# Two-slot residual tile stored without the output bias, which GpSimd adds later on the reloaded shared-expert rows

A Trainium2 kernel in raw Bass, reviewed for correctness before it was run.

## The reference

~~~python
import numpy as np
import jax
import jax.numpy as jnp
def _softmax(x, axis=-1):
    return jax.nn.softmax(x, axis=axis)
def _gelu(x):
    return jax.nn.gelu(x, approximate=True)
def _silu(x):
    return jax.nn.silu(x)
def _sigmoid(x):
    return jax.nn.sigmoid(x)
def _layernorm(x, axis=-1, eps=1e-05):
    m = jnp.mean(x, axis=axis, keepdims=True)
    v = jnp.var(x, axis=axis, keepdims=True)
    return (x - m) / jnp.sqrt(v + eps)
def _scatter_add(tgt, idx, src, axis=0):
    return tgt.at[idx].add(src)
def _segment_sum(src, seg, n):
    return jax.ops.segment_sum(src, seg, n)
kernel_name = 'mk_xattn_ffn_d1_seqx_r4_84614f'
def setup_inputs(seed: int=0):
    np.random.seed(seed)
    _w = jnp.asarray
    def _rec_inputs():
        import jax
        import jax.numpy as jnp
        _rk = jax.random.key(seed)
        x = 7.22e-05 + 1 * jax.random.normal(jax.random.fold_in(_rk, 1), (8, 512, 512), jnp.float32)
        _lenS = 512 - jax.random.randint(jax.random.fold_in(_rk, 7), (8,), 0, max(1, 512 // 4) + 1, jnp.int32)
        _lenS2 = 64 - jax.random.randint(jax.random.fold_in(_rk, 8), (8,), 0, max(1, 64 // 4) + 1, jnp.int32)
        _ctx_512P = jax.random.normal(jax.random.fold_in(_rk, 11), (8, 16, 128), jnp.float32)
        _ctx_512c = jax.random.dirichlet(jax.random.fold_in(_rk, 511), 0.3 * jnp.ones((16,), jnp.float32), (8, 64))
        _ctx_512t = jnp.einsum('bsk,bkd->bsd', _ctx_512c, _ctx_512P)
        _ctx_512t = _ctx_512t * jax.lax.rsqrt(jnp.mean(jnp.square(_ctx_512t)) + 1e-12) * 0.953939
        ctx_512 = -0.000514642 + 1.00011 * (_ctx_512t + 0.3 * jax.random.normal(jax.random.fold_in(_rk, 611), (8, 64, 128), jnp.float32))
        return (x, ctx_512)
    x, ctx_512 = _rec_inputs()
    def _L0_xattn_setup():
        import jax, jax.numpy as jnp
        import numpy as np
        B, S, H, NH, L = (2, 512, 512, 16, 128)
        HD = H // NH
        key = jax.random.key(seed)
        k1, k2, k3, k4, k5 = jax.random.split(key, 5)
        scale = 0.02
        return {'q': jax.random.normal(k1, (B, S, H), dtype=jnp.float32), 'latent_kv': jax.random.normal(k2, (B, S, L), dtype=jnp.float32), 'Wq': jax.random.normal(k3, (H, H), dtype=jnp.float32) * scale, 'Wkv_expand': jax.random.normal(k4, (2 * H, L), dtype=jnp.float32) * scale, 'Wout': jax.random.normal(k5, (H, H), dtype=jnp.float32) * scale}
    _L0_xattn_all = _L0_xattn_setup()
    _L0_xattn_in = {k: v for k, v in _L0_xattn_all.items() if k in ('Wq', 'Wkv_expand', 'Wout')}
    del _L0_xattn_all
    def _L0_ffn_setup():
        import jax, jax.numpy as jnp
        import numpy as np
        H = 512
        E = 8
        K = 2
        I = 256
        NS = 1
        B, S = (2, 512)
        key = jax.random.key(seed)
        ks = jax.random.split(key, 12)
        std = 0.02
        return {'hidden_states': jax.random.normal(ks[0], (B, S, H), dtype=jnp.float32), 'router_w': jax.random.normal(ks[1], (E, H), dtype=jnp.float32) * std, 'wg': jax.random.normal(ks[2], (E, H, I), dtype=jnp.float32) * std, 'wu': jax.random.normal(ks[3], (E, H, I), dtype=jnp.float32) * std, 'wd': jax.random.normal(ks[4], (E, I, H), dtype=jnp.float32) * std, 'sg_w': jax.random.normal(ks[5], (H, I * NS), dtype=jnp.float32) * std, 'sg_b': jnp.zeros((I * NS,), dtype=jnp.float32), 'su_w': jax.random.normal(ks[6], (H, I * NS), dtype=jnp.float32) * std, 'su_b': jnp.zeros((I * NS,), dtype=jnp.float32), 'sd_w': jax.random.normal(ks[7], (I * NS, H), dtype=jnp.float32) * std, 'sd_b': jnp.zeros((H,), dtype=jnp.float32)}
    _L0_ffn_all = _L0_ffn_setup()
    _L0_ffn_in = {k: v for k, v in _L0_ffn_all.items() if k in ('router_w', 'wg', 'wu', 'wd', 'sg_w', 'sg_b', 'su_w', 'su_b', 'sd_w', 'sd_b')}
    del _L0_ffn_all
    return {'x': x, 'ctx_512': ctx_512, 'L0_xattn_Wq': _L0_xattn_in['Wq'], 'L0_xattn_Wkv_expand': _L0_xattn_in['Wkv_expand'], 'L0_xattn_Wout': _L0_xattn_in['Wout'], 'L0_ffn_router_w': _L0_ffn_in['router_w'], 'L0_ffn_wg': _L0_ffn_in['wg'], 'L0_ffn_wu': _L0_ffn_in['wu'], 'L0_ffn_wd': _L0_ffn_in['wd'], 'L0_ffn_sg_w': _L0_ffn_in['sg_w'], 'L0_ffn_sg_b': _L0_ffn_in['sg_b'], 'L0_ffn_su_w': _L0_ffn_in['su_w'], 'L0_ffn_su_b': _L0_ffn_in['su_b'], 'L0_ffn_sd_w': _L0_ffn_in['sd_w'], 'L0_ffn_sd_b': _L0_ffn_in['sd_b']}
def reference(x, ctx_512, L0_xattn_Wq, L0_xattn_Wkv_expand, L0_xattn_Wout, L0_ffn_router_w, L0_ffn_wg, L0_ffn_wu, L0_ffn_wd, L0_ffn_sg_w, L0_ffn_sg_b, L0_ffn_su_w, L0_ffn_su_b, L0_ffn_sd_w, L0_ffn_sd_b):
    import jax
    import jax.numpy as jnp
    def _L0_xattn_ref(q, latent_kv, Wq, Wkv_expand, Wout):
        import jax, jax.numpy as jnp
        import numpy as np
        B, S, H, NH, L = (2, 512, 512, 16, 128)
        HD = H // NH
        b, sq, _ = q.shape
        sk = latent_kv.shape[1]
        qp = q @ Wq.T
        kv = latent_kv @ Wkv_expand.T
        k, v = jnp.split(kv, 2, axis=-1)
        qh = qp.reshape(b, sq, NH, HD).transpose(0, 2, 1, 3)
        kh = k.reshape(b, sk, NH, HD).transpose(0, 2, 1, 3)
        vh = v.reshape(b, sk, NH, HD).transpose(0, 2, 1, 3)
        inv_sqrt_d = 1.0 / jnp.sqrt(jnp.float32(HD))
        scores = jnp.einsum('bhqd,bhkd->bhqk', qh, kh) * inv_sqrt_d
        causal = jnp.tril(jnp.ones((sq, sk), dtype=bool))
        scores = jnp.where(causal, scores, jnp.finfo(scores.dtype).min)
        attn = jax.nn.softmax(scores, axis=-1)
        out = jnp.einsum('bhqk,bhkd->bhqd', attn, vh)
        out = out.transpose(0, 2, 1, 3).reshape(b, sq, H)
        return out @ Wout.T
    def _L0_ffn_ref(hidden_states, router_w, wg, wu, wd, sg_w, sg_b, su_w, su_b, sd_w, sd_b):
        import jax, jax.numpy as jnp
        import numpy as np
        H = 512
        E = 8
        K = 2
        I = 256
        NS = 1
        B, S = (2, 512)
        x = hidden_states.reshape(-1, H)
        T = x.shape[0]
        logits = x @ router_w.T
        scores, top_idx = jax.lax.top_k(logits, K)
        comb = jnp.zeros((T, E), dtype=x.dtype).at[jnp.arange(T)[:, None], top_idx].set(scores)
        g = jnp.einsum('td,edi->eti', x, wg)
        u = jnp.einsum('td,edi->eti', x, wu)
        h = jax.nn.silu(g) * u
        y = jnp.einsum('eti,eid->etd', h, wd)
        moe_out = jnp.einsum('etd,te->td', y, comb)
        se = jax.nn.silu(x @ sg_w + sg_b) * (x @ su_w + su_b) @ sd_w + sd_b
        out = (moe_out + se).reshape(hidden_states.shape)
        return out
    x = x + _L0_xattn_ref(_layernorm(x, axis=-1), ctx_512, L0_xattn_Wq, L0_xattn_Wkv_expand, L0_xattn_Wout)
    x = x + _L0_ffn_ref(_layernorm(x, axis=-1), L0_ffn_router_w, L0_ffn_wg, L0_ffn_wu, L0_ffn_wd, L0_ffn_sg_w, L0_ffn_sg_b, L0_ffn_su_w, L0_ffn_su_b, L0_ffn_sd_w, L0_ffn_sd_b)
    return x
_drawn_inputs = setup_inputs
def setup_inputs(seed=0):
    import zlib
    import numpy as np
    out = dict(_drawn_inputs(seed))
    spreads = {'L0_ffn_sg_b': (0.0, 0.8), 'L0_ffn_su_b': (0.0, 0.8), 'L0_ffn_sd_b': (0.0, 0.1)}
    factors = {'L0_xattn_Wq': 23.894}
    for name, (base, spread) in spreads.items():
        noise = np.random.default_rng([zlib.crc32(name.encode()), seed]).standard_normal(out[name].shape)
        drawn = base * np.exp(spread * noise) if base else spread * noise
        out[name] = jnp.asarray(drawn.astype(out[name].dtype))
    for name, factor in factors.items():
        out[name] = (out[name] * factor).astype(out[name].dtype)
    return out
~~~

## The kernel before

This version passed the check below.

Parts that the change does not touch are left out, as marked.

~~~python
import concourse.bass as bass
from concourse import mybir
from contextlib import ExitStack
F32 = mybir.dt.float32
F16 = mybir.dt.float16
I32 = mybir.dt.int32
U32 = mybir.dt.uint32
ALU = mybir.AluOpType
ACT = mybir.ActivationFunctionType
AX = mybir.AxisListType
P = 128
B, S, H = 8, 512, 512
NH, HD = 16, 32
SK, L = 64, 128
E, I = 8, 256
C = H // P
CI = I // P
PAIRS = NH // 2
HPC = P // HD
TPB = S // P
T = B * S // P
TOKENS = T * P
SLOTS = 2 * T + E - 1
VW = HD + 1
ROW = H + E
Y_RING = 4
ADD_BEHIND = 6
LAG = 6
ROUTE_AT = 10
HOT_AT = ROUTE_AT + 7
ENTRIES = T + SLOTS
EPS = 1e-5
BIG = 3.4e38
MASKED = -3.0e38
FAR = 8192.0
TINY = 2.0 ** -50
SCALE = float(HD) ** -0.5
GU = C * 2 * I
WE = GU + CI * H
PIECE = 512
PIECES = WE // PIECE
SHARED_PIECES = ((0, 1), (2, 3, 4), (5,))
EXPERT_PARTS = ((0, GU // 2), (GU // 2, GU // 2), (GU, WE - GU))
W_UP = 2.0 ** 14
X_UP = 2.0 ** 11
P_UP = 2.0 ** 14
KV_UP = 2.0 ** 6
Q_DOWN = 2.0 ** -20
XW = 1.0 / (X_UP * W_UP)
M_CTX, M_WK, M_WV, M_WQ, M_WO, M_R, M_GU, M_DOWN, M_BIAS = range(9)
N_MAG = 9
GROUPS = ((M_CTX, M_WO), (M_WO, M_GU), (M_GU, N_MAG))
MAGS = M_WO
MAG_BANK = (6, 4, 5)
VALUE_GROUPS = ((0, 6, 2), (6, 0, 2), (2, 6, 1), (3, 6, 1), (4, 6, 1), (5, 6, 1))
VALUE_PARTS = 2 * len(VALUE_GROUPS)
(S_K, S_V, S_EXP, S_X1, S_GU, S_HID, S_BASE, S_R, S_TMP, S_TMP2) = range(10)
N_SC = 10
def xattn_moe(nc, x, ctxT, wqT, wkT, wvT, woT, routerT, experts, shared, sh_b, sd_b, out):
    xn_dram = nc.dram_tensor("normed_tokens", [TOKENS, ROW], F32, kind="Internal").ap()
    xT_dram = nc.dram_tensor("normed_turned", [TOKENS, 2 * H], F16, kind="Internal").ap()
    mag_dram = nc.dram_tensor("magnitudes", [E * P * 3], F32, kind="Internal").ap()
    stack = ExitStack()
    with stack:
        def sb(name, shape, dt=F32):
            return stack.enter_context(nc.sbuf_tensor(name, shape, dt))
        def sem(name):
            return stack.enter_context(nc.semaphore(name))
# ... lines 69 to 92 left out
        sh_bias = sb("sh_bias", [P, 4])
        sd_bias = sb("sd_bias", [P, H])
        ident16 = sb("ident16", [P, P], mybir.dt.bfloat16)
        too_late = sb("too_late", [P, SK], mybir.dt.bfloat16)
# ... lines 97 to 107 left out
        epow = sb("epow", [P, E, 2])
        einv = sb("einv", [P, E, 2])
        esc = sb("esc", [P, E, 2])
        x_in = sb("x_in", [P, 4, ROW])
        xn1 = sb("xn1", [P, H])
        xn1T = sb("xn1T", [P, 2, C, P], F16)
        qT = sb("qT", [P, 2, C, P], F16)
        probs = sb("probs", [P, NH, SK])
        probsT = sb("probsT", [P, 2, PAIRS, P], F16)
        attn = sb("attn", [P, NH, HD])
        attnT = sb("attnT", [P, 2, C, P], F16)
        xy = sb("xy", [P, 2, H])
        x1, base = xy[:, 0, :], xy[:, 1, :]
        xn2 = sb("xn2", [P, 2, ROW])
        xn2T = sb("xn2T", [P, 2, C, P], F16)
        silu_g = sb("silu_g", [P, I])
        hid = sb("hid", [P, I])
        hidT = sb("hidT", [P, 4, 2, CI, P], F16)
        xn2p = sb("xn2p", [P, 2, H], F16)
        hid_parts = xn2p[:, :, :].rearrange("p r (v i) -> p r v i", v=2)
        tabs = sb("tabs", [P, 4 * SLOTS])
        piece = sb("piece", [P, PIECE])
        mag_rows = sb("mag_rows", [P, P * 3])
        stats = sb("stats", [P, 2, 6])
        moments = sb("moments", [P, 2, 2])
        rstd = sb("rstd", [P, 2, 3])
        recip = sb("recip", [P, NH])
        head_max = sb("head_max", [P, NH])
# ... lines 136 to 138 left out
        TE = T * E
# ... lines 140 to 143 left out
        te = dict(t=T, e=E)
        xn2_flat = xn2[:, :, :].rearrange("p a h -> p (a h)")
        tri = xn1[:, 0:P]
        ones_pp = xn1[:, P:2 * P]
# ... lines 148 to 151 left out
        QUADS = T // 4
# ... lines 153 to 159 left out
        SE = SLOTS * E
# ... lines 161 to 175 left out
        GATE_BANK, UP_BANK, DOWN_BANK, XG_BANK, RANK_BANK, HOT_BANK, LAST_BANK = (5, 7), (2, 3), (0, 1), (4, 6), 4, 6, 4
        GU_BANK, HT_BANK = GATE_BANK, UP_BANK
        y = w_q[:, :, :].rearrange("p v w -> p (v w)").bitcast(F32).rearrange("p (r w) -> p r w", r=Y_RING)
        attn_flat = attn[:, :, :].rearrange("p h d -> p (h d)")
        y_w = sb("y_w", [P, 4, 1])
        y_w_terms = sb("y_w_terms", [P, E])
        psum = stack.enter_context(nc.psum_tensor("psum", [P, 8, 512], F32))
# ... lines 183 to 186 left out
        waits_met = sem("waits_met")
        ctx_in, wq_in, wo_in, wsh_in, bias_in = [sem(n) for n in ("ctx_in", "wq_in", "wo_in", "wsh_in", "bias_in")]
        const_made, const_ready, kv_zeroed = sem("const_made"), sem("const_ready"), sem("kv_zeroed")
        mags_ready, mags_turned, diag_ready, mags_spread, maxima_read, scale_chain, scales_ready = [sem(n) for n in (
# ... lines 191 to 197 left out
        xa_loaded = [sem(f"xa_loaded{i}") for i in range(2)]
        xr_loaded = [sem(f"xr_loaded{i}") for i in range(2)]
        ln_chain = [sem("ln1_chain"), sem("ln2_chain")]
        ln_var = [sem("ln1_var"), sem("ln2_var")]
        ln_eps = [sem("ln1_eps"), sem("ln2_eps")]
        ln_pow = [sem("ln1_pow"), sem("ln2_pow")]
        ln_rstd = [sem("ln1_rstd"), sem("ln2_rstd")]
        xn1_ready, xn1T_mm, xn1T_hi, xn1T_ready, q_mm, qT_hi, qT_ready = [sem(n) for n in (
            "xn1_ready", "xn1T_mm", "xn1T_hi", "xn1T_ready", "q_mm", "qT_hi", "qT_ready")]
        scores_mm, max_ready, shifted, probs_ready = [sem(n) for n in ("scores_mm", "max_ready", "shifted", "probs_ready")]
        probsT_mm, probsT_hi, probsT_ready, av_mm, recip_ready, attn_ready = [sem(n) for n in (
            "probsT_mm", "probsT_hi", "probsT_ready", "av_mm", "recip_ready", "attn_ready")]
        attnT_mm, attnT_hi, attnT_ready, proj_mm, x1_ready, x1b_ready = [sem(n) for n in (
            "attnT_mm", "attnT_hi", "attnT_ready", "proj_mm", "x1_ready", "x1b_ready")]
        xn2_ready, xn2_hi, xn2_parts, xn2_turned, xT_stored, router_mm, logits_ready, logits_stored, base_stored = [
            sem(n) for n in ("xn2_ready", "xn2_hi", "xn2_parts", "xn2_turned", "xT_stored", "router_mm",
                             "logits_ready", "logits_stored", "base_stored")]
        xn2_stored = [sem(f"xn2_stored{i}") for i in range(2)]
        terms_ready = sem("terms_ready")
        sums_ready, wq_scale_ready = sem("sums_ready"), sem("wq_scale_ready")
        route_const, route_chain, both_ready, rank_mm = [sem(n) for n in (
            "route_const", "route_chain", "both_ready", "rank_mm")]
        hot_ready, hot_used = sem("hot_ready"), sem("hot_used")
        gather_ready, add_ready, experts_ready, tables_ready = [sem(n) for n in (
            "gather_ready", "add_ready", "experts_ready", "tables_ready")]
        adds_ready, add_turn = sem("adds_ready"), sem("add_turn")
        y_added = [sem(f"y_added{i}") for i in range(2)]
        gathered = [sem(f"gathered{i}") for i in range(4)]
        shared_in = [sem(f"shared_in{i}") for i in range(4)]
        base_back = [sem(f"base_back{i}") for i in range(Y_RING)]
        y_stored = [sem(f"y_stored{i}") for i in range(Y_RING)]
        xg_mm, xgT_hi, xgT_ready, gate_mm, up_mm, silu_ready, hid_ready, hidT_hi, hidT_ready = [
            sem(n) for n in ("xg_mm", "xgT_hi", "xgT_ready", "gate_mm", "up_mm", "silu_ready", "hid_ready", "hidT_hi", "hidT_ready")]
# ... lines 231 to 238 left out
        def wait(eng, semaphore, value):
            if not isinstance(value, int) or value > 0:
                eng.wait_ge(semaphore, value)
        def plain(eng):
            eng.sem_inc(waits_met, 1)
        def over_tiles(eng, step, entry):
            for b in range(3):
                for j in range(TPB):
                    step(b, j)
            with eng.Fori(3, B) as b:
                for j in range(TPB):
                    step(b, j)
            for tile in range(T, T + LAG):
                step(tile // TPB, tile % TPB)
                if tile > T:
                    entry(2 * (tile - T) - 2)
# ... lines 255 to 270 left out
        def raw_piece(e, k):
            return exp_raw[:, bass.ds(e * WE + k * PIECE, PIECE)]
        def split_piece(e, v, k):
            return w_exp[:, bass.ds(e, 1), v, k * PIECE:(k + 1) * PIECE].rearrange("p o w -> p (o w)")
        def value_parts(v, n):
            first, at, k = VALUE_GROUPS[n]
# ... lines 277 to 282 left out
        def _(sp):
            def load_x(tile, j):
                wait(sp, xn1_ready, tile - 1)
                sp.dma_start(x_in[:, j % 2, 0:H], x[bass.ds(tile * P, P), :]).then_inc(xa_loaded[j % 2], 16)
            def load_again(tile, j):
                wait(sp, x1_ready, tile - 1)
                sp.dma_start(x_in[:, 2 + j % 2, 0:H], x[bass.ds(tile * P, P), :]).then_inc(xr_loaded[j % 2], 16)
            def load_expert(e, n):
                start, size = EXPERT_PARTS[n]
                wait(sp, expert_in, 16 * (3 * e + n))
                sp.dma_start(exp_raw[:, bass.ds(e * WE + start, size)],
                             experts[:, bass.ds(e, 1), start:start + size].rearrange("p o w -> p (o w)")
                             ).then_inc(expert_in, 16)
            def to_dram(e):
                sp.wait_ge(e_mags, 3 * (e + 1))
                sp.dma_start(mag_dram[bass.ds(e * P * 3, P * 3)].rearrange("(p n) -> p n", n=3), emag[:, :]
                             ).then_inc(e_mags_stored, 16)
            def from_dram(e):
                sp.wait_ge(e_mags_stored, 16 * (e + 1))
                sp.dma_start(mag_rows[:, :], mag_dram[bass.ds(e * P * 3, P * 3)].partition_broadcast(P)
                             ).then_inc(e_mags_back, 16)
            def step(b, j):
                tile = TPB * b + j
                t3, t5, t6 = tile - 3, tile - 5, tile - 6
                if j == 0 and found(b - 2) is not None:
                    from_dram(b - 2)
                if live(tile + 1) and not (isinstance(b, int) and (b, j) == (0, 0)):
                    load_x(tile + 1, j + 1)
                if live(t3):
                    load_again(t3, j + 1)
                if isinstance(tile, int) and tile == T + 1:
                    load_shared(0)
                if live(t6):
                    sp.wait_ge(xn2_turned, 16 * (t6 + 1))
                    sp.dma_start(xT_dram[bass.ds(t6 * P, P), :], xn2T[:, :, :, :].rearrange("p v c q -> p (v c q)")
                                 ).then_inc(xT_stored, 16)
                if live(t5):
                    sp.wait_ge(x1b_ready, t5 + 1)
                    sp.dma_start(out[bass.ds(t5 * P, P), :], base).then_inc(base_stored, 16)
                e = found(b)
                if j >= 2 and e is not None:
                    load_expert(e, j - 2)
                if j == 0 and found(b - 1) is not None:
                    load_expert(b - 1, 2)
                if j == 3 and found(b - 1) is not None:
                    to_dram(b - 1)
                if isinstance(tile, int) and tile == T + 1:
                    load_shared(1)
                if live(t5):
                    sp.wait_ge(xn2_ready, t5 + 1)
                    sp.dma_start(xn_dram[bass.ds(t5 * P, P), 0:H], xn2[:, (j + 1) % 2, 0:H]
                                 ).then_inc(xn2_stored[(j + 1) % 2], 16)
                if live(t5):
                    sp.wait_ge(xn2_parts, t5 + 1)
                    wait(sp, router_mm, t5)
                    wait(sp, xT_stored, 16 * t5)
                    plain(sp)
                    sp.dma_start_transpose(xn2T[:, :, :, :].rearrange("p v c q -> p (v c) q"),
                                           xn2p[:, :, :].rearrange("p v h -> p (v h)")).then_inc(xn2_turned, 16)
                if live(t6):
                    sp.wait_ge(logits_ready, t6 + 1)
                    sp.dma_start(xn_dram[bass.ds(t6 * P, P), H:ROW],
                                 logits[:, bass.ds(t6, 1), :].rearrange("p o e -> p (o e)")).then_inc(logits_stored, 16)
            def load_shared(n):
                if n >= 4:
                    sp.wait_ge(up_mm, n - 3)
                else:
                    sp.wait_ge((q_mm, scores_mm, av_mm, av_mm)[n], T)
                sp.wait_ge(xT_stored, 16 * (n + 1))
                sp.dma_start(xgT[n % 4].rearrange("p v c q -> p (v c q)"), xT_dram[n * P:(n + 1) * P, :]
                             ).then_inc(shared_in[n % 4], 16)
            def load_base(n):
                if n >= Y_RING:
                    sp.wait_ge(y_stored[n % Y_RING], 16 * (n // Y_RING))
                sp.wait_ge(base_stored, 16 * (n + 1))
                sp.dma_start(y[:, n % Y_RING, :], out[n * P:(n + 1) * P, :]).then_inc(base_back[n % Y_RING], 16)
            def store_shared(n):
                sp.wait_ge(y_ready, n + 1)
                sp.dma_start(out[n * P:(n + 1) * P, :], y[:, n % Y_RING, :]).then_inc(y_stored[n % Y_RING], 16)
            def entry(n):
                if 0 <= n - 4 < T:
                    store_shared(n - 4)
                if 0 <= n - 1 < T:
                    load_base(n - 1)
                if n + 3 < T:
                    load_shared(n + 3)
            load_x(0, 0)
# ... lines 370 to 377 left out
            sp.dma_start(sh_raw, shared).then_inc(wsh_in, 16)
            sp.dma_start(sh_bias[:, :], sh_b).then_inc(bias_in, 16)
            sp.dma_start(sd_bias[:, :], sd_b.partition_broadcast(P)).then_inc(bias_in, 16)
            for b in range(3):
                for j in range(TPB):
                    step(b, j)
            sp.wait_ge(wsh_split, 7)
# ... lines 385 to 388 left out
            with sp.Fori(3, B - 1) as b:
                for j in range(TPB):
                    step(b, j)
            for j in range(TPB):
                step(B - 1, j)
            for tile in range(T, T + LAG):
                step(tile // TPB, tile % TPB)
                if tile == T + 2:
                    load_shared(2)
# ... lines 398 to 421 left out
        def _(pool):
# ... lines 423 to 439 left out
            def inv_std(which, tile):
                pool.wait_ge(ln_var[which], tile + 1)
                wait(pool, (xn1_ready, xn2_ready)[which], tile)
                plain(pool)
                pool.tensor_scalar(rstd[:, which, 0:1], moments[:, which, 1:2], EPS, (1.0, X_UP ** -2)[which], ALU.add,
# ... lines 445 to 450 left out
                pool.tensor_scalar(rstd[:, which, 2:3], moments[:, which, 0:1], -1.0, rstd[:, which, 1:2],
                                   ALU.mult, ALU.mult).then_inc(ln_rstd[which], 1)
            def low_piece(e, k):
                pool.wait_ge(piece_hi, 2 * (e * PIECES + k + 1))
                plain(pool)
                pool.tensor_tensor(split_piece(e, 1, k), piece[:, :], split_piece(e, 0, k),
# ... lines 457 to 481 left out
            def batch_keys(b):
                for h in range(HPC):
                    rows = slice(HD * h, HD * h + HD)
                    plain(pool)
                    pool.tensor_copy(k_bd[rows, :, :, h, :], k_all[rows, :, :, bass.ds(b * SK, SK)]).then_inc(k_bd_ready, 1)
                    pool.wait_ge(k_bd_ready, HPC * b + h + 1)
            def batch_values(b):
                for h in range(2):
                    rows = slice(SK * h, SK * h + SK)
                    plain(pool)
                    pool.tensor_copy(v_bd[rows, :, :, h, 0:HD],
                                     v_all[rows, :, bass.ds(b, 1), :, :].rearrange("p v o r d -> p v (o r) d")
                                     ).then_inc(v_bd_ready, 1)
                    pool.wait_ge(v_bd_ready, 2 * b + h + 1)
            def step(b, j):
                tile = TPB * b + j
                t2, t3, t4, t5, t6 = [tile - n for n in range(2, 7)]
                e, pieces = pieces_at(b, j)
                if live(tile):
# ... lines 501 to 503 left out
                if j == 3 and live(t3) and not (isinstance(t3, int) and t3 == 0):
# ... lines 505 to 508 left out
                    batch_values(b)
                if live(t5):
                    pool.wait_ge(xn2_hi, t5 + 1)
                    if j == 3:
                        wait(pool, v_bd_ready, 2 * (b + 1) if live(t3) else 0)
                    plain(pool)
                    pool.tensor_tensor(xn2p[:, 1, :], xn2[:, (j + 1) % 2, 0:H], xn2p[:, 0, :],
                                       ALU.subtract).then_inc(xn2_parts, 1)
                if pieces:
                    low_piece(e, pieces[0])
                if j == 1 and live(t2 + 1):
                    wait(pool, scores_mm, t2 + 1)
                    if isinstance(b, int) and b == 0:
                        pool.wait_ge(k_split, 1)
                    pool.wait_ge(ln_rstd[0], tile + 1)
                    if live(t5):
                        pool.wait_ge(xn2_parts, t5 + 1)
                    batch_keys(b)
                if live(t6):
                    pool.wait_ge(terms_ready, t6 + 1)
                    plain(pool)
                    pool.tensor_tensor(logits[:, bass.ds(t6, 1), :].rearrange("p o e -> p (o e)"), logit_terms[:, j % 2, 0:E],
                                       logit_terms[:, j % 2, E:2 * E], ALU.add).then_inc(logits_ready, 1)
                if live(t4):
                    inv_std(1, t4)
                    pool.wait_ge(x1_ready, t4 + 1)
                    wait(pool, base_stored, 16 * t4)
                    if isinstance(t4, int) and t4 == 0:
                        pool.wait_ge(bias_in, 32)
                    pool.tensor_tensor(base, x1, sd_bias[:, :], ALU.add).then_inc(x1b_ready, 1)
                if len(pieces) > 1:
                    low_piece(e, pieces[1])
            for b in range(3):
                for j in range(TPB):
                    step(b, j)
            with pool.Fori(3, B) as b:
                for j in range(TPB):
                    step(b, j)
            for tile in range(T, T + LAG):
                step(tile // TPB, tile % TPB)
            pool.wait_ge(av_mm, T)
            pool.wait_ge(xn1T_mm, T)
            pool.wait_ge(x1_ready, T)
            pool.memset(tri, 1.0).then_inc(route_const, 1)
            pool.memset(ones_pp, 1.0).then_inc(route_const, 1)
            pool.wait_ge(route_const, 1)
            pool.affine_select(out=tri, in_=tri, compare_op=ALU.is_ge, fill=0.0, base=-1,
                               pattern=[[1, P]], channel_multiplier=-1).then_inc(route_const, 1)
            def iota(dst, pattern, base_value, per_partition):
                pool.iota(dst, pattern=pattern, base=base_value, channel_multiplier=per_partition,
                          allow_small_or_imprecise_dtypes=True).then_inc(route_const, 1)
            iota(rev.rearrange("p (t e) -> p t e", **te), [[0, T], [-1, E]], E, 0)
            iota(steps128.rearrange("p (e t) -> p e t", **te), [[0, E], [P, T]], 0, 0)
            iota(iota_p16, [[1, P]], 0, 0)
            iota(iota_s, [[1, SLOTS]], 0, 0)
            iota(iota_s16, [[1, SLOTS]], 0, 0)
            iota(iota_e, [[1, E]], 0, 0)
            iota(token_no.rearrange("p (h t) -> p h t", h=2), [[0, 2], [P, T // 2]], 1, 1)
            iota(adds_before_f[:, 0, :], [[16, (SLOTS - 1) // 2], [0, 2]], 0, 0)
            for k in range(PIECES):
                low_piece(E - 1, k)
            pool.wait_ge(gather_ready, 1)
            for i in range(2):
                pool.wait_ge(xn2_stored[i], 16 * T // 2)
            pool.wait_ge(logits_stored, 16 * T)
            def gather(t):
                wait(pool, y_w_ready, t - 3)
                pool.indirect_dma_start(x_in[:, t % 4, :], None, xn_dram,
                                        bass.IndirectOffsetOnAxis(gather_at[:, t:t + 1], 0)
                                        ).then_inc(gathered[t % 4], 16)
            def add(t):
                pool.wait_ge(y_ready, T + t + 1)
                wait(pool, y_added[t % 2], 16 * (t // 2))
                if t in (1, 2):
                    pool.wait_ge(y_added[(t - 1) % 2], 16 * ((t + 1) // 2))
                wait(pool, add_turn, t - 2)
                pool.indirect_dma_start(out, bass.IndirectOffsetOnAxis(add_at[:, t:t + 1], 0),
                                        y[:, t % Y_RING, :], None, bounds_check=TOKENS - 1, oob_is_err=False,
                                        compute_op=ALU.add).then_inc(y_added[t % 2], 16)
            for t in range(SLOTS + ADD_BEHIND):
                if t < SLOTS:
                    gather(t)
                if t == ADD_BEHIND:
                    pool.wait_ge(add_ready, 1)
                    for i in range(Y_RING):
                        pool.wait_ge(y_stored[i], 16 * T // Y_RING)
                if t >= ADD_BEHIND:
                    add(t - ADD_BEHIND)
            for i in range(2):
                pool.wait_ge(y_added[i], 16 * ((SLOTS + 1 - i) // 2))
        @block.scalar
        def _(act):
# ... lines 601 to 640 left out
            def expert_sums(e, n):
# ... lines 642 to 645 left out
                start, size = EXPERT_PARTS[n]
                plain(act)
                act.activation(sums_out, exp_raw[:, bass.ds(e * WE + start, size)], (ACT.Square, ACT.Square, ACT.Abs)[n],
                               accum_out=emag[:, n:n + 1]).then_inc(e_mags, 1)
            def high_piece(e, k):
                which = 0 if k < GU // PIECE else 1
                esc_now = esc[:, bass.ds(e, 1), which]
                act.wait_ge(e_scales_ready, e + 1)
                wait(act, piece_split, e * PIECES + k)
                plain(act)
                copy(split_piece(e, 0, k), raw_piece(e, k), esc_now, piece_hi)
                copy(piece[:, :], raw_piece(e, k), esc_now, piece_hi)
            def step(b, j):
                tile = TPB * b + j
                t1, t2, t3, t4, t5, t6 = [tile - n for n in range(1, 7)]
                e, pieces = pieces_at(b, j)
                if live(t2):
# ... lines 663 to 666 left out
                if live(t4):
                    act.wait_ge(attnT_mm, t4 + 1)
                    copy(flat(attnT[:, 0, :, :]), bank(4), 1.0, attnT_hi)
                if live(t3):
                    for n in range(2):
                        act.wait_ge(probsT_mm, 2 * t3 + n + 1)
                        copy(probsT_flat[:, 4 * P * n:4 * P * n + 4 * P], bank(n), P_UP, probsT_hi)
                if live(t1) and not (isinstance(t1, int) and t1 == 0):
                    turn_first(t1)
                if live(t5):
                    act.wait_ge(ln_rstd[1], t5 + 1)
                    wait(act, xn2_stored[(j + 1) % 2], 16 * (TPB // 2 * b + (j - 5) // 2))
                    act.activation(xn2[:, (j + 1) % 2, 0:H], x1, ACT.Identity, bias=rstd[:, 1, 2:3],
                                   scale=rstd[:, 1, 1:2]).then_inc(xn2_ready, 1)
                if live(t5):
                    act.wait_ge(xn2_ready, t5 + 1)
                    wait(act, xn2_turned, 16 * t5)
                    copy(xn2p[:, 0, :], xn2[:, (j + 1) % 2, 0:H], 1.0, xn2_hi)
                if isinstance(t2, int) and t2 == 0:
                    high_values(1)
                if live(tile):
                    act.wait_ge(ln_rstd[0], tile + 1)
                    act.activation(xn1[:, :], x_in[:, j % 2, 0:H], ACT.Identity, bias=rstd[:, 0, 2:3],
                                   scale=rstd[:, 0, 1:2]).then_inc(xn1_ready, 1)
                if isinstance(tile, int):
                    more_weights(tile)
                if live(t6):
                    act.wait_ge(router_mm, t6 + 1)
                    wait(act, logits_ready, t6 - 1)
                    copy(logit_terms[:, j % 2, :], psum[:, 6, 0:2 * E], sc[:, S_R:S_R + 1], terms_ready)
                if pieces:
# ... lines 698 to 761 left out
        def _(dve):
# ... lines 763 to 839 left out
            def third_magnitudes():
                dve.wait_ge(bias_in, 32)
                magnitude(M_BIAS, sh_bias[:, :])
            def second_scales():
# ... lines 844 to 870 left out
            def expert_scales(e, n):
# ... lines 872 to 893 left out
                if n == 6:
                    dve.tensor_scalar(esc[:, bass.ds(e, 1), :].rearrange("p o n -> p (o n)"), i2, W_UP, None, ALU.mult
                                      ).then_inc(e_scales_ready, 1)
            def step(b, j):
                tile = TPB * b + j
                t1, t2, t3, t4 = [tile - n for n in range(1, 5)]
                e = found(b - 1)
                scaled = found(b - 2) if j == 1 else None
                begun = found(b - 2) if j == 0 else None
                if live(tile):
                    dve.wait_ge(xa_loaded[j % 2], 16 * (TPB // 2 * b + j // 2 + 1))
                    stage_stats(0, x_in[:, j % 2, 0:H], tile)
                if live(tile):
# ... lines 907 to 912 left out
                if live(t4):
                    dve.wait_ge(attnT_hi, t4 + 1)
                    dve.tensor_tensor(flat(attnT[:, 1, :, :]), bank(4), flat(attnT[:, 0, :, :]),
                                      ALU.subtract).then_inc(attnT_ready, 1)
                if isinstance(t4, int) and t4 == 0:
                    for k in (2, 3):
# ... lines 919 to 947 left out
                    dve.wait_ge(max_ready, t2 + 1)
                    dve.tensor_tensor(probs[:, :, :], scores, head_max[:, :, None].to_broadcast([P, NH, SK]),
                                      ALU.subtract).then_inc(shifted, 1)
                if isinstance(b, int) and (b, j) == (1, 1):
                    spread_maxima(3)
                if isinstance(t2, int) and t2 == 0:
                    low_values(1)
                if begun is not None:
                    expert_scales(begun, 0)
                if live(t4):
                    dve.wait_ge(proj_mm, t4 + 1)
                    dve.wait_ge(xr_loaded[j % 2], 16 * (TPB // 2 * b + j // 2 - 1))
                    wait(dve, x1b_ready, t4)
                    wait(dve, xn2_ready, t4)
                    dve.scalar_tensor_tensor(x1, bank(4), col(sc, S_X1), x_in[:, 2 + j % 2, 0:H], ALU.mult,
                                             ALU.add).then_inc(x1_ready, 1)
                    dve.wait_ge(x1_ready, t4 + 1)
                    stage_stats(1, x1, t4)
                if begun is not None:
                    expert_scales(begun, 1)
                if scaled is not None:
                    expert_scales(scaled, 5)
                if live(t3):
                    dve.wait_ge(av_mm, t3 + 1)
                    av = psum[:, 0:2, 0:4 * 2 * VW].rearrange("p n (q w) -> p n q w", w=VW)
                    dve.reciprocal(recip[:, :].rearrange("p (n q) -> p n q", n=2), av[:, :, :, HD]).then_inc(recip_ready, 1)
                if live(t4):
                    join_stats(1, t4)
                if live(t3):
                    dve.wait_ge(recip_ready, t3 + 1)
                    wait(dve, attnT_mm, t3)
                    dve.tensor_tensor(attn[:, :, :].rearrange("p (n q) d -> p n q d", n=2), av[:, :, :, 0:HD],
                                      recip[:, :].rearrange("p (n q) -> p n q", n=2)[:, :, :, None].to_broadcast(
# ... lines 981 to 1014 left out
            def route_first():
                dve.wait_ge(logits_ready, T)
                dve.wait_ge(route_const, 11)
                pick(logits[:, :, :], oneh1)
# ... lines 1019 to 1051 left out
            def route_hot(quad):
                if quad == 0:
                    dve.wait_ge(xT_stored, 16 * T)
                wait(dve, hot_used, quad - 1)
                def digits(a, width):
# ... lines 1057 to 1126 left out
            def entry(n):
# ... lines 1128 to 1164 left out
                        low(flat(hidT[:, m % 4, 1, :, :]), hid[:, :], col(sc, S_HID), flat(hidT[:, m % 4, 0, :, :]), hidT_ready)
                    else:
                        if tm == 0:
                            dve.wait_ge(hidT_ready, m)
                        wait(dve, parts_ready, tm)
                        dve.scalar_tensor_tensor(hid[:, :], psum[:, GU_BANK[m % 2], I:2 * I], up_scale_at[:, tm:tm + 1],
                                                 silu_g[:, :], ALU.mult, ALU.mult).then_inc(hid_ready, 1)
                kd = down_at(n)
                if kd is not None:
                    k, tk = kd, ranked(kd)
                    dve.wait_ge(down_mm, k + 1)
                    if tk is None:
                        dve.wait_ge(base_back[k % Y_RING], 16 * (k // Y_RING + 1))
                        dve.scalar_tensor_tensor(y[:, k % Y_RING, :], bank(DOWN_BANK[k % 2]), col(sc, S_BASE),
                                                 y[:, k % Y_RING, :], ALU.mult, ALU.add).then_inc(y_ready, 1)
                    else:
                        if tk < Y_RING:
                            dve.wait_ge(y_stored[k % Y_RING], 16 * (k // Y_RING))
                        else:
                            dve.wait_ge(y_added[tk % 2], 16 * (tk // 2 - 1))
                        dve.tensor_scalar(y[:, k % Y_RING, :], bank(DOWN_BANK[k % 2]), y_w[:, tk % 4, :], None, ALU.mult
                                          ).then_inc(y_ready, 1)
            dve.wait_ge(const_ready, 2)
            over_tiles(dve, step, entry)
        @block.tensor
        def _(pe):
# ... lines 1191 to 1194 left out
            PASSES = ((0, 0), (0, 1), (1, 0))
# ... lines 1196 to 1251 left out
            def step(b, j):
# ... lines 1253 to 1266 left out
                if live(t4):
                    pe.wait_ge(attn_ready, t4 + 1)
                    wait(pe, x1_ready, t4)
                    if isinstance(t4, int) and t4 == 0:
                        pe.wait_ge(maxima_read, 2)
# ... lines 1272 to 1305 left out
                if live(t6):
                    pe.wait_ge(xn2_turned, 16 * (t6 + 1))
                    wait(pe, terms_ready, t6)
                    if isinstance(t6, int) and t6 == 0:
# ... lines 1310 to 1312 left out
                    for c in range(C):
                        for a in ((0, 1), (1, 0))[c == C - 1]:
# ... lines 1315 to 1317 left out
                            else:
                                last = pe.matmul(psum[:, 6, 0:E], xn2T[:, 1, c, :], w_r[:, 0, c * E:(c + 1) * E],
                                                 start=False, stop=False)
                    last.then_inc(router_mm, 1)
                if live(t4):
                    pe.wait_ge(attnT_ready, t4 + 1)
                    if isinstance(t4, int) and t4 == 0:
                        pe.wait_ge(wo_split, 4)
# ... lines 1326 to 1341 left out
            def rank():
                pe.wait_ge(both_ready, 1)
                pe.wait_ge(route_const, 3)
                pe.wait_ge(x1_ready, T)
                pe.matmul(psum[:, RANK_BANK, 0:TE], tri, both, start=True, stop=True)
                pe.matmul(psum[:, RANK_BANK, TE:2 * TE], ones_pp, both, start=True, stop=True).then_inc(rank_mm, 1)
# ... lines 1348 to 1362 left out
            def entry(n):
# ... lines 1364 to 1411 left out
                if t is not None:
                    if t == 0:
                        pe.wait_ge(experts_ready, 1)
                        pe.wait_ge(piece_split, E * PIECES)
                    expert_now[t % 4] = expert_at(t)
            over_tiles(pe, step, entry)
def kernel(**inputs):
# ... lines 1419 to 1444 left out
    args = [nc.dram_tensor(n, v.shape, mybir.dt.from_np(v.dtype), kind="ExternalInput").ap() for n, v in arrays.items()]
    out = nc.dram_tensor("out", [TOKENS, H], F32, kind="ExternalOutput").ap()
# ... lines 1447 to 1450 left out
~~~

## The change

The residual tile `x1` gets two alternating slots in `xy`, so the Vector engine can start the next residual before the store and normalisation of the previous one have finished. The tile is stored to `out` as it is, and the separate biased copy `base` disappears from the tile loop, together with its GpSimd add and its semaphore. The bias `sd_bias` is added on GpSimd after `load_base` brings the rows back into the `y` ring. The last expert's low pieces and the first four gathers are interleaved with these additions.

~~~diff
--- before.py
+++ after.py
@@ -116,9 +116,8 @@
         probsT = sb("probsT", [P, 2, PAIRS, P], F16)
         attn = sb("attn", [P, NH, HD])
         attnT = sb("attnT", [P, 2, C, P], F16)
         xy = sb("xy", [P, 2, H])
-        x1, base = xy[:, 0, :], xy[:, 1, :]
         xn2 = sb("xn2", [P, 2, ROW])
         xn2T = sb("xn2T", [P, 2, C, P], F16)
         silu_g = sb("silu_g", [P, I])
         hid = sb("hid", [P, I])
@@ -206,13 +205,14 @@
             "xn1_ready", "xn1T_mm", "xn1T_hi", "xn1T_ready", "q_mm", "qT_hi", "qT_ready")]
         scores_mm, max_ready, shifted, probs_ready = [sem(n) for n in ("scores_mm", "max_ready", "shifted", "probs_ready")]
         probsT_mm, probsT_hi, probsT_ready, av_mm, recip_ready, attn_ready = [sem(n) for n in (
             "probsT_mm", "probsT_hi", "probsT_ready", "av_mm", "recip_ready", "attn_ready")]
-        attnT_mm, attnT_hi, attnT_ready, proj_mm, x1_ready, x1b_ready = [sem(n) for n in (
-            "attnT_mm", "attnT_hi", "attnT_ready", "proj_mm", "x1_ready", "x1b_ready")]
-        xn2_ready, xn2_hi, xn2_parts, xn2_turned, xT_stored, router_mm, logits_ready, logits_stored, base_stored = [
+        attnT_mm, attnT_hi, attnT_ready, proj_mm, x1_ready = [sem(n) for n in (
+            "attnT_mm", "attnT_hi", "attnT_ready", "proj_mm", "x1_ready")]
+        xn2_ready, xn2_hi, xn2_parts, xn2_turned, xT_stored, router_mm, logits_ready, logits_stored = [
             sem(n) for n in ("xn2_ready", "xn2_hi", "xn2_parts", "xn2_turned", "xT_stored", "router_mm",
-                             "logits_ready", "logits_stored", "base_stored")]
+                             "logits_ready", "logits_stored")]
+        base_stored, y_biased = [sem(f"base_stored{i}") for i in range(2)], sem("y_biased")
         xn2_stored = [sem(f"xn2_stored{i}") for i in range(2)]
         terms_ready = sem("terms_ready")
         sums_ready, wq_scale_ready = sem("sums_ready"), sem("wq_scale_ready")
         route_const, route_chain, both_ready, rank_mm = [sem(n) for n in (
@@ -316,10 +316,10 @@
                     sp.wait_ge(xn2_turned, 16 * (t6 + 1))
                     sp.dma_start(xT_dram[bass.ds(t6 * P, P), :], xn2T[:, :, :, :].rearrange("p v c q -> p (v c q)")
                                  ).then_inc(xT_stored, 16)
                 if live(t5):
-                    sp.wait_ge(x1b_ready, t5 + 1)
-                    sp.dma_start(out[bass.ds(t5 * P, P), :], base).then_inc(base_stored, 16)
+                    sp.wait_ge(x1_ready, t5 + 1)
+                    sp.dma_start(out[bass.ds(t5 * P, P), :], xy[:, (j + 1) % 2, :]).then_inc(base_stored[(j + 1) % 2], 16)
                 e = found(b)
                 if j >= 2 and e is not None:
                     load_expert(e, j - 2)
                 if j == 0 and found(b - 1) is not None:
@@ -353,9 +353,9 @@
                              ).then_inc(shared_in[n % 4], 16)
             def load_base(n):
                 if n >= Y_RING:
                     sp.wait_ge(y_stored[n % Y_RING], 16 * (n // Y_RING))
-                sp.wait_ge(base_stored, 16 * (n + 1))
+                sp.wait_ge(base_stored[n % 2], 16 * (n // 2 + 1))
                 sp.dma_start(y[:, n % Y_RING, :], out[n * P:(n + 1) * P, :]).then_inc(base_back[n % Y_RING], 16)
             def store_shared(n):
                 sp.wait_ge(y_ready, n + 1)
                 sp.dma_start(out[n * P:(n + 1) * P, :], y[:, n % Y_RING, :]).then_inc(y_stored[n % Y_RING], 16)
@@ -530,13 +530,8 @@
                     pool.tensor_tensor(logits[:, bass.ds(t6, 1), :].rearrange("p o e -> p (o e)"), logit_terms[:, j % 2, 0:E],
                                        logit_terms[:, j % 2, E:2 * E], ALU.add).then_inc(logits_ready, 1)
                 if live(t4):
                     inv_std(1, t4)
-                    pool.wait_ge(x1_ready, t4 + 1)
-                    wait(pool, base_stored, 16 * t4)
-                    if isinstance(t4, int) and t4 == 0:
-                        pool.wait_ge(bias_in, 32)
-                    pool.tensor_tensor(base, x1, sd_bias[:, :], ALU.add).then_inc(x1b_ready, 1)
                 if len(pieces) > 1:
                     low_piece(e, pieces[1])
             for b in range(3):
                 for j in range(TPB):
@@ -564,10 +559,16 @@
             iota(iota_s16, [[1, SLOTS]], 0, 0)
             iota(iota_e, [[1, E]], 0, 0)
             iota(token_no.rearrange("p (h t) -> p h t", h=2), [[0, 2], [P, T // 2]], 1, 1)
             iota(adds_before_f[:, 0, :], [[16, (SLOTS - 1) // 2], [0, 2]], 0, 0)
-            for k in range(PIECES):
-                low_piece(E - 1, k)
+            def add_bias(n):
+                pool.wait_ge(base_back[n % Y_RING], 16 * (n // Y_RING + 1))
+                pool.tensor_tensor(y[:, n % Y_RING, :], y[:, n % Y_RING, :], sd_bias[:, :], ALU.add).then_inc(y_biased, 1)
+            pool.wait_ge(bias_in, 32)
+            for n in range(T - 4):
+                if 0 <= n - ROUTE_AT - 1 < PIECES:
+                    low_piece(E - 1, n - ROUTE_AT - 1)
+                add_bias(n)
             pool.wait_ge(gather_ready, 1)
             for i in range(2):
                 pool.wait_ge(xn2_stored[i], 16 * T // 2)
             pool.wait_ge(logits_stored, 16 * T)
@@ -584,9 +585,12 @@
                 wait(pool, add_turn, t - 2)
                 pool.indirect_dma_start(out, bass.IndirectOffsetOnAxis(add_at[:, t:t + 1], 0),
                                         y[:, t % Y_RING, :], None, bounds_check=TOKENS - 1, oob_is_err=False,
                                         compute_op=ALU.add).then_inc(y_added[t % 2], 16)
-            for t in range(SLOTS + ADD_BEHIND):
+            for t in range(4):
+                gather(t)
+                add_bias(T - 4 + t)
+            for t in range(4, SLOTS + ADD_BEHIND):
                 if t < SLOTS:
                     gather(t)
                 if t == ADD_BEHIND:
                     pool.wait_ge(add_ready, 1)
@@ -675,9 +679,9 @@
                     turn_first(t1)
                 if live(t5):
                     act.wait_ge(ln_rstd[1], t5 + 1)
                     wait(act, xn2_stored[(j + 1) % 2], 16 * (TPB // 2 * b + (j - 5) // 2))
-                    act.activation(xn2[:, (j + 1) % 2, 0:H], x1, ACT.Identity, bias=rstd[:, 1, 2:3],
+                    act.activation(xn2[:, (j + 1) % 2, 0:H], xy[:, (j + 1) % 2, :], ACT.Identity, bias=rstd[:, 1, 2:3],
                                    scale=rstd[:, 1, 1:2]).then_inc(xn2_ready, 1)
                 if live(t5):
                     act.wait_ge(xn2_ready, t5 + 1)
                     wait(act, xn2_turned, 16 * t5)
@@ -956,10 +960,12 @@
                     expert_scales(begun, 0)
                 if live(t4):
                     dve.wait_ge(proj_mm, t4 + 1)
                     dve.wait_ge(xr_loaded[j % 2], 16 * (TPB // 2 * b + j // 2 - 1))
-                    wait(dve, x1b_ready, t4)
-                    wait(dve, xn2_ready, t4)
+                    wait(dve, base_stored[j % 2], 16 * (TPB // 2 * b + j // 2 - 2))
+                    wait(dve, xn2_ready, t4 - 1)
+                    plain(dve)
+                    x1 = xy[:, j % 2, :]
                     dve.scalar_tensor_tensor(x1, bank(4), col(sc, S_X1), x_in[:, 2 + j % 2, 0:H], ALU.mult,
                                              ALU.add).then_inc(x1_ready, 1)
                     dve.wait_ge(x1_ready, t4 + 1)
                     stage_stats(1, x1, t4)
@@ -1173,9 +1179,9 @@
                 if kd is not None:
                     k, tk = kd, ranked(kd)
                     dve.wait_ge(down_mm, k + 1)
                     if tk is None:
-                        dve.wait_ge(base_back[k % Y_RING], 16 * (k // Y_RING + 1))
+                        dve.wait_ge(y_biased, k + 1)
                         dve.scalar_tensor_tensor(y[:, k % Y_RING, :], bank(DOWN_BANK[k % 2]), col(sc, S_BASE),
                                                  y[:, k % Y_RING, :], ALU.mult, ALU.add).then_inc(y_ready, 1)
                     else:
                         if tk < Y_RING:
~~~

## The check

The check is the build for the chip, then a run in the instruction-level simulator with its race detector on. The run must end, and the outputs must be finite and agree with the reference within bounds. The ways it can end:

A. it passes
B. a data race: two accesses to the same memory (SBUF, PSUM or DRAM) that nothing orders, a PSUM bank conflict among them
C. a semaphore race: a wait that different increments can meet, or an increment or clear that is not ordered with a wait and can change what the wait sees
D. deadlock or hang: instructions wait on each other for ever, whether the build finds the cycle, the simulator stops, or the run times out
E. NaN or inf turns up in an output or on the way
F. wrong values: finite, but they differ from the reference by more than the check allows
G. a read of memory that was never written or still holds another tile's data, or an access out of bounds
H. the build refuses the kernel: no space, an operand or instruction that the hardware rules do not allow, or a check of the builder such as low-precision accumulation
I. the chip stops the program with an error

## The review, before the run

**Slots of `xy`.** `t4 = tile - 4` has the parity of `j`, and `t5` that of `j + 1`. The Vector write `xy[:, j % 2, :]` therefore matches the store and the ACT read at `xy[:, (j + 1) % 2, :]`. Before reusing a slot, the Vector engine waits for `base_stored[j % 2]` at `16 * (TPB // 2 * b + j // 2 - 2)`, which is `16 * (t4 // 2)`. That covers every earlier store of that parity. `wait(dve, xn2_ready, t4 - 1)` covers the ACT read of tile `t4 - 2`. Safe.

**Counts on `base_stored`.** Only one store per parity is in flight, because the next one needs an `x1` that waited for the last. `load_base` waits for `16 * (n // 2 + 1)` on parity `n % 2`, which is correct. `waits_met` has no visible waiter, so the added `plain(dve)` is harmless.

**Statistics.** The old wait on `xn2_ready` at `t4` also proved that GpSimd had read `moments[:, 1, :]` of the previous tile. That proof is gone. `join_stats` is not shown. The first layernorm already has the same one-tile overlap through the same helper, so a wait on `ln_rstd` there is likely. Some risk of a race remains. `rstd` itself is guarded by `wait(pool, (xn1_ready, xn2_ready)[which], tile)`.

**The `y` ring.** The order is `base_back`, GpSimd add, `y_biased`, Vector, `y_ready`, store, `y_stored`, next load. It is sound for each slot. The bias add is only moved, so the numerics are fine.

**Last expert's pieces.** `low_piece(E - 1, k)` now precedes `add_bias(11 + k)`. ACT's `high_piece` also waits on `piece_split`. This works if ACT issues piece `k` near entry `11 + k`, which the offset suggests.

**Start of the shared phase.** This is the least trustworthy place. `dve.wait_ge(y_biased, k + 1)` replaces a wait on a DMA that SP issued early. GpSimd runs `add_bias(0)` only after its whole tile loop, through step 37 (`T + LAG - 1`). Step 37 has `t6 = 31` and waits for `terms_ready` at 32. ACT produces that in its step 37, after `router_mm` reaches 32 in PE's step 37.

PE and the Vector engine run `over_tiles`, which interleaves entries with the draining steps: `entry(2 * (tile - T) - 2)` after each step past `T`. Entry 6 follows step 36, and the omitted odd entries presumably sit beside the even ones, since `ROUTE_AT` is 10. PE must therefore pass entry 6, and probably 7, before it reaches step 37.

The lag of `down_at` is hidden, but it is bounded. SP stores `n - 4` in entry `n`. `hidT`, `y`, `y_w` and `expert_now` are rings of four. So `down(0)` falls at about entry 2 to 5.

- With lag 3, the Vector engine stops in entry 3. GpSimd still needs `ln_var[1]` for tile 31, which the Vector engine makes in step 35. If entry 3 stands ahead of that, this is a direct cycle.
- With lag 4, it stops in entry 4. PE's `down(2)` in entry 6 needs bank `DOWN_BANK[0]` back, which means `y_ready` at 1. PE never reaches the router of tile 31, so `terms_ready` never reaches 32.
- With lag 5, the same block falls in entry 7, and the gate banks also wait for a stalled Vector engine.

SP probably adds another arm. `store_shared(0)` in its entry 4 waits for `y_ready` at 1. If its entries are interleaved in the same way, the transpose of tile 31 in SP's step 36 lies behind that wait.

Before the change the Vector engine needed only `base_back`, which SP issues in entry 1 with no dependence on GpSimd finishing its tiles. Nothing visible lets GpSimd add the first biases inside its draining steps.

**Build.** Removing the names `x1` and `base` is safe only if no omitted line uses them. Operand shapes and dtypes are ordinary, and the net change is one semaphore.

Chances: A 9%, B 8%, C 1%, D 77%, E 1%, F 1%, G 1%, H 2%, I 0%.

Forecast: D.

## The result

The version deadlocked.

~~~text
DeadlockException: Deadlock detected!
simulate(): machine quiescent with 19 timeline(s) still parked — deadlock:
  core 0 I-10179: parked on DeviceAcquire { device: Engine { engine: PE, component: WAIT_STAGE }, role: OTHER, parts: DeviceParts { mask: 65535, mode: 0 } }
  core 0 I-10179: parked on SemWait { wait: SyncWait { sync_type: semaphore, id: 245, ant_name: Some("y_ready"), wait_mode: sem_ge_imm, wait_value: Some(1), wait_reg: None }, receive_overhead_ns: 29 }
  core 0 I-10180: parked on DeviceAcquire { device: Engine { engine: PE, component: WAIT_STAGE }, role: OTHER, parts: DeviceParts { mask: 65535, mode: 0 } }
  core 0 I-10181: parked on DeviceAcquire { device: Engine { engine: PE, component: WAIT_STAGE }, role: OTHER, parts: DeviceParts { mask: 65535, mode: 0 } }
  core 0 I-10182: parked on DeviceAcquire { device: Engine { engine: PE, component: WAIT_STAGE }, role: OTHER, parts: DeviceParts { mask: 65535, mode: 0 } }
  core 0 I-10183: parked on DeviceAcquire { device: Engine { engine: PE, component: WAIT_STAGE }, role: OTHER, parts: DeviceParts { mask: 65535, mode: 0 } }
  core 0 I-10184: parked on DeviceAcquire { device: Engine { engine: PE, component: WAIT_STAGE }, role: OTHER, parts: DeviceParts { mask: 65535, mode: 0 } }
  core 0 I-10186: parked on DeviceAcquire { device: Engine { engine: PE, component: WAIT_STAGE }, role: OTHER, parts: DeviceParts { mask: 65535, mode: 0 } }
  core 0 I-2667: parked on SemWait { wait: SyncWait { sync_type: semaphore, id: 173, ant_name: Some("xn2_hi"), wait_mode: sem_ge_imm, wait_value: Some(32), wait_reg: None }, receive_overhead_ns: 8 }
  core 0 I-4275: parked on SemWait { wait: SyncWait { sync_type: semaphore, id: 224, ant_name: Some("hid_ready"), wait_mode: sem_ge_imm, wait_value: Some(4), wait_reg: None }, receive_overhead_ns: 8 }
  core 0 I-4277: parked on DeviceAcquire { device: Engine { engine: Activation, component: WAIT_STAGE }, role: OTHER, parts: DeviceParts { mask: 65535, mode: 0 } }
  core 0 I-6019: parked on SemWait { wait: SyncWait { sync_type: semaphore, id: 182, ant_name: Some("y_biased"), wait_mode: sem_ge_imm, wait_value: Some(1), wait_reg: None }, receive_overhead_ns: 7 }
  core 0 I-6022: parked on DeviceAcquire { device: Engine { engine: DVE, component: WAIT_STAGE }, role: OTHER, parts: DeviceParts { mask: 65535, mode: 0 } }
  core 0 I-702: parked on SemWait { wait: SyncWait { sync_type: semaphore, id: 172, ant_name: Some("xn2_ready"), wait_mode: sem_ge_imm, wait_value: Some(32), wait_reg: None }, receive_overhead_ns: 0 }
  Core 0: PL waits for ACT, ACT waits for DVE, DVE waits for PL.
[cut]
~~~

## The repair

A later version passed the same check. Against the failing version:

~~~diff
--- before.py
+++ after.py
@@ -487,18 +487,23 @@
                     pool.wait_ge(k_bd_ready, HPC * b + h + 1)
             def batch_values(b):
                 for h in range(2):
                     rows = slice(SK * h, SK * h + SK)
                     plain(pool)
                     pool.tensor_copy(v_bd[rows, :, :, h, 0:HD],
                                      v_all[rows, :, bass.ds(b, 1), :, :].rearrange("p v o r d -> p v (o r) d")
                                      ).then_inc(v_bd_ready, 1)
                     pool.wait_ge(v_bd_ready, 2 * b + h + 1)
+            def add_bias(n):
+                if n == 0:
+                    pool.wait_ge(bias_in, 32)
+                pool.wait_ge(base_back[n % Y_RING], 16 * (n // Y_RING + 1))
+                pool.tensor_tensor(y[:, n % Y_RING, :], y[:, n % Y_RING, :], sd_bias[:, :], ALU.add).then_inc(y_biased, 1)
             def step(b, j):
                 tile = TPB * b + j
                 t2, t3, t4, t5, t6 = [tile - n for n in range(2, 7)]
                 e, pieces = pieces_at(b, j)
                 if live(tile):
                     inv_std(0, tile)
                 if isinstance(tile, int):
                     more_weights(tile)
                 if j == 3 and live(t3) and not (isinstance(t3, int) and t3 == 0):
@@ -535,18 +540,21 @@
                     low_piece(e, pieces[1])
             for b in range(3):
                 for j in range(TPB):
                     step(b, j)
             with pool.Fori(3, B) as b:
                 for j in range(TPB):
                     step(b, j)
             for tile in range(T, T + LAG):
                 step(tile // TPB, tile % TPB)
+                if tile > T + 2:
+                    for n in range(2):
+                        add_bias(2 * (tile - T - 3) + n)
             pool.wait_ge(av_mm, T)
             pool.wait_ge(xn1T_mm, T)
             pool.wait_ge(x1_ready, T)
             pool.memset(tri, 1.0).then_inc(route_const, 1)
             pool.memset(ones_pp, 1.0).then_inc(route_const, 1)
             pool.wait_ge(route_const, 1)
             pool.affine_select(out=tri, in_=tri, compare_op=ALU.is_ge, fill=0.0, base=-1,
                                pattern=[[1, P]], channel_multiplier=-1).then_inc(route_const, 1)
             def iota(dst, pattern, base_value, per_partition):
@@ -554,23 +562,19 @@
                           allow_small_or_imprecise_dtypes=True).then_inc(route_const, 1)
             iota(rev.rearrange("p (t e) -> p t e", **te), [[0, T], [-1, E]], E, 0)
             iota(steps128.rearrange("p (e t) -> p e t", **te), [[0, E], [P, T]], 0, 0)
             iota(iota_p16, [[1, P]], 0, 0)
             iota(iota_s, [[1, SLOTS]], 0, 0)
             iota(iota_s16, [[1, SLOTS]], 0, 0)
             iota(iota_e, [[1, E]], 0, 0)
             iota(token_no.rearrange("p (h t) -> p h t", h=2), [[0, 2], [P, T // 2]], 1, 1)
             iota(adds_before_f[:, 0, :], [[16, (SLOTS - 1) // 2], [0, 2]], 0, 0)
-            def add_bias(n):
-                pool.wait_ge(base_back[n % Y_RING], 16 * (n // Y_RING + 1))
-                pool.tensor_tensor(y[:, n % Y_RING, :], y[:, n % Y_RING, :], sd_bias[:, :], ALU.add).then_inc(y_biased, 1)
-            pool.wait_ge(bias_in, 32)
-            for n in range(T - 4):
+            for n in range(6, T - 4):
                 if 0 <= n - ROUTE_AT - 1 < PIECES:
                     low_piece(E - 1, n - ROUTE_AT - 1)
                 add_bias(n)
             pool.wait_ge(gather_ready, 1)
             for i in range(2):
                 pool.wait_ge(xn2_stored[i], 16 * T // 2)
             pool.wait_ge(logits_stored, 16 * T)
             def gather(t):
                 wait(pool, y_w_ready, t - 3)
~~~

## Which parts matter

Each of these was run through the same check:

- only the part of the repair at lines 496 to 496 (from `def step(b, j):`) of the failing version: deadlocked, as before
- the repair without its part at lines 544 to 544 (from `pool.wait_ge(av_mm, T)`) of the failing version: deadlocked, as before
- the repair without its part at lines 563 to 567 (from `def add_bias(n):`) of the failing version: failed with a data race ("RaceCondition: Single-core race (core 0) / READ(w_q) without proper synchronization with prior op WRITE(w_q) which is DVE instruction #588, but this READ is only synchronized with DVE instructions through #577. / Prior Instruction I-6087 : DVE TensorScalarPtr wait:S[y_biased]>=5 out=[dt.float32@w_q_set:[[2048, 128], [1, 512]]] in=[dt.float32@psum_set:[[4096, 128], [1, 512]], dt.float32@sc_set+6:[[10, 128], [1, 1]], dt.float32@w_q_set:[[2048, 128], [1, 512]]] op0=AluOpType.mult reverse0=False op1=AluOpType.add reverse1=False apply_transpose=False is_tenso")

## Why

**The fault.** The change makes the Vector engine's shared phase depend on GpSimd: `dve.wait_ge(y_biased, k + 1)` replaces a wait on `base_back`, which SP's DMAs raise. GpSimd raises `y_biased` only in `add_bias`. The first call stands after GpSimd's whole drain loop `for tile in range(T, T + LAG):`. PE and the Vector engine, and by the bracketing below ACT too, work on entries between those same draining steps.

**Code order, then the waits.**

- GpSimd: step 36, then step 37, then `add_bias(0)`. It is parked on `xn2_hi` at 32. With `pool.wait_ge(xn2_hi, t5 + 1)`, t5 is 31, so this is step 36.
- ACT raises `xn2_hi` to 32 in its own step 36, after `xn2_ready` reaches 32. SP is parked on `xn2_ready` at 32, so ACT has not got there. GpSimd passed its step 35, which needed `xn2_hi` at 31, so ACT did pass that copy in step 35. ACT is parked on `hid_ready` at 4. That wait is in omitted code; by this bracketing it lies after step 35's copy and before step 36's, which fits the entries run after step 35.
- The Vector engine raises `hid_ready` in its entries. It is parked on `y_biased` at 1, with k = 0, and the fourth `hid_ready` lies behind that wait.

So the Vector engine waits for GpSimd, GpSimd for ACT, and ACT for the Vector engine. The tool prints this cycle: "PL waits for ACT, ACT waits for DVE, DVE waits for PL." PE on `y_ready` at 1 and SP on `xn2_ready` are held by the cycle and are not needed to close it.

Before the change, the first Vector wait (k = 0) was met by SP's `load_base`, without GpSimd having to finish its drain loop.

**The repair.** The curing lines are the calls placed in GpSimd's drain loop under `if tile > T + 2:`. They run `add_bias(0)` and `add_bias(1)` after step 35, 2 and 3 after step 36, and 4 and 5 after step 37. The first two now precede the wait on `xn2_hi` at 32, so the Vector engine can go on and ACT gets its `hid_ready`. This removes the cycle in program order; it does not merely quiet the checker. Without these calls the run deadlocked as before.

Moving the definition of `add_bias` up only makes the name available; alone it still deadlocked. Moving the `bias_in` wait into `n == 0` keeps the bias load ahead of its first use.

Changing the later loop to `range(6, T - 4)` does not act on the deadlock, but the repair needs it. Without it, `add_bias(0)` to `add_bias(5)` run twice, and `y_biased` runs up to six ahead of the true count. The run then failed with a race on `w_q`, the storage under `y`. The prior write waited for `y_biased` at 5, so k = 4 and slot 0. The reader is cut from the message. A second `add_bias` on slot 0, whose `base_back` wait is already met, would fit.

The two `xy` slots, the per-parity `base_stored`, and the changed ACT and store reads are untouched by the repair and passed with it.

**Not settled.** The bodies of the entries and `down_at` are left out, so the exact entry in which the Vector engine stops is not shown. Whether moving fewer than six additions would do was not run.

## On a chip

Yes, the kernel would hang: the cycle is made of in-order semaphore waits in the kernel's own engine programs, and no timing of the engines can satisfy them. The Trainium skill's page "Debugging Trainium Hangs" lists an unsatisfiable set of semaphore waits as a cause of kernel hangs. No chip run is shown.

## The review in hindsight

The letter and the root were right. The deciding step was "GpSimd runs `add_bias(0)` only after its whole tile loop", set against the Vector engine's need for the first bias inside the interleaved entries.

The middle of the predicted cycle was off. The review put GpSimd's block in step 37, on `terms_ready` at 32, with PE failing to reach the last router product. The tool shows GpSimd one step earlier, on `xn2_hi` at 32, and ACT itself held on `hid_ready` at 4. PE's stop on `y_ready` at 1, which the review also predicted, is in the report. ACT was treated as free to reach its late steps; the review did not ask whether ACT's entries are interleaved with its draining steps as well. The visible line `pool.wait_ge(xn2_hi, t5 + 1)` in step 36 deserved the same question as `terms_ready`. The end of ACT's program is left out, so its exact wait could not be read.

The suggested SP arm, a wait in `store_shared(0)` ahead of step 36, is not in the report: SP had reached step 36. The direct cycle over `ln_var[1]` is ruled out as well, because GpSimd got past its step 35 wait for `ln_var[1]` at 32. The doubt about `moments` did not show up: the repaired version passed with those lines unchanged.

## What to carry to other kernels

When a stage moves to another engine, or to another place in its engine's program, place the new producer in that engine's program order and list every wait that stands before it. If consumers start a later phase while the earlier one still drains, the producer must stand ahead of any wait in its own program that those consumers, directly or through other engines, satisfy only after their own wait on the producer. When an addition guarded by a counting semaphore is moved earlier, take those trips out of the old loop: here, with the deadlock cured, the doubled trips left a data race.
